# A change to a kernel

A Trainium2 kernel in raw Bass. Each change is traced through the code before it is run; then its result is given, and at the end why.

## The inputs

From the reference program:

~~~python
kernel_name = 'mk_recurrent_d1_jaxref_r8_4fe92c'
~~~

The reference program's inputs, by name, type and shape:

~~~text
L0_attn_x: float32 [8, 512, 128]
L0_attn_uv_w: float32 [128, 256]
L0_attn_o_w: float32 [128, 128]
L0_attn_rpe_pos_w: float32 [1, 32]
L0_attn_rpe_ln_w: float32 [3, 32]
L0_attn_rpe_ln_b: float32 [3, 32]
L0_attn_rpe_fc_w: float32 [3, 32, 32]
L0_attn_rpe_out_ln_w: float32 [32]
L0_attn_rpe_out_ln_b: float32 [32]
L0_attn_rpe_out_w: float32 [32, 128]
L0_ffn_W1: float32 [8, 128, 512]
L0_ffn_b1: float32 [8, 512]
L0_ffn_W2: float32 [8, 512, 128]
L0_ffn_b2: float32 [8, 128]
L0_ffn_Wr: float32 [128, 8]
L0_ffn_br: float32 [8]
L0_ffn_gamma: float32 [128]
L0_ffn_beta: float32 [128]
~~~

## The kernel

This version passes the check below. Parts that the changes do not touch are left out, as marked.

~~~python
from contextlib import ExitStack
import numpy as np
import concourse.bass as bass
from concourse import mybir
ALU = mybir.AluOpType
ACT = mybir.ActivationFunctionType
AX = mybir.AxisListType.X
F32 = mybir.dt.float32
F32R = mybir.dt.float32r
U32 = mybir.dt.uint32
P = 128
B, S, D = 8, 512, 128
E, F, TOPK = 8, 512, 2
R, L = 32, 3
NT = S // P
NC = S // 2 // P
KC = S // P
LC = S // P
FC = F // P
RG = P // R
PW = 2 * S // RG
GB = 4
HT = TOPK * FC
EPS = 1e-5
GAMMA = 0.99
LAYER_AT = [3, 6, 8, 10]
STEPS = 13
ROUTER_AT = B
LAGS_AT = 0
SPECTRUM_AT = [2, 3, 4, 5]
FORTH_AT = [7, 9, 11, 13, 30, 32, 34, 36]
BACK_AT = [16, 18, 20, 22, 39, 41, 43, 45]
YT_AT = [14, 17, 24, 33, 40, 48, 56]
S_AT = [19, 21, 25, 28, 42, 46, 52, 59]
TANH_AT = [18, 21, 27, 36, 43, 51, 59]
DVE_JOBS = [
    ("w2", 0), ("w2", 1), ("products", 0), ("products", 1), ("w2", 2), ("products", 2),
    ("products", 3), ("sum", 0), ("split", 4), ("norm", 0), ("conv", 0), ("sum", 1), ("split", 5),
    ("norm", 1), ("conv", 1), ("w2", 3), ("result", 0), ("conv", 2), ("split", 6), ("result", 1),
    ("conv", 3), ("split", 7), ("sum", 2), ("w2", 4), ("norm", 2), ("result", 2),
    ("products", 4), ("products", 5), ("w2", 5), ("sum", 3), ("products", 6), ("norm", 3),
    ("products", 7), ("result", 3), ("conv", 4), ("sum", 4), ("conv", 5), ("norm", 4),
    ("w2", 6), ("conv", 6), ("result", 4), ("conv", 7), ("sum", 5), ("w2", 7), ("norm", 5),
    ("result", 5), ("sum", 6), ("norm", 6), ("result", 6), ("sum", 7), ("norm", 7), ("result", 7)]
POOL_JOBS = [
    ("w1", 0), ("cs", 0), ("w1", 1), ("spectrum", 0), ("w1", 2), ("fold", 4), ("spectrum", 1), ("fold", 5),
    ("spectrum", 2), ("spectrum", 3), ("root", 0), ("affine", 0), ("w1", 3), ("root", 1), ("fold", 6),
    ("affine", 1), ("fold", 7), ("w1", 4), ("root", 2), ("affine", 2),
    ("spectrum", 4), ("w1", 5), ("spectrum", 5), ("root", 3), ("spectrum", 6), ("affine", 3),
    ("spectrum", 7), ("w1", 6), ("root", 4), ("affine", 4), ("w1", 7), ("root", 5), ("affine", 5),
    ("root", 6), ("affine", 6), ("root", 7), ("affine", 7)]
STORES = [[], [], [0], [1, 2], [3], [4], [5], [6, 7]]
RELOADS = [[0, 1, 2, 3], [], [4], [5, 6], [7], [], [], []]
def shape_tables():
    k = (np.arange(S) + 0.5) * (2 * np.pi / (2 * S))
    n = S / 2 - 0.5 - np.arange(S // 2)
    cs = np.stack([np.cos(np.outer(n, k)), np.sin(np.outer(n, k))])
    fwd = cs.reshape(2, NC, P, S).transpose(2, 1, 0, 3)
    inv = cs.transpose(2, 0, 1).reshape(KC, P, 2, S // 2).transpose(1, 0, 2, 3)
    lag = np.arange(S)
    decay = GAMMA ** lag / S * np.where(lag == 0, 0.5, 1.0)
    al = np.stack([np.cos(np.outer(lag, k)), -np.sin(np.outer(lag, k))]) * decay[None, :, None]
    al = al.reshape(2, LC, P, S).transpose(2, 1, 0, 3)
    same = np.kron(np.eye(RG), np.ones((R, R)))
    sign = np.zeros((P, 4))
    for g, (even, odd) in enumerate([(0, 1), (2, 3), (0, 1), (2, 3)]):
        sign[g * R:(g + 1) * R, even] = 1
        sign[g * R:(g + 1) * R, odd] = 1 if g < 2 else -1
    c128 = np.concatenate([np.eye(P), same, sign], axis=1)
    rep = np.tile(np.eye(R), (1, RG))
    half = np.arange(PW)
    pos = np.stack([half, half + PW, -half, -half - PW])
    mask4 = np.kron(np.eye(RG), np.ones((1, R)))
    c4 = np.concatenate([pos, mask4], axis=1)
    c8 = np.concatenate([np.tile(np.arange(E), (B, 1)), np.eye(B), np.ones((B, P))], axis=1)
    f = np.float32
    c32 = np.zeros((R, P + PW + P))
    c32[:, 0:P] = rep
    c32[0:RG, P:] = c4
    wide = np.zeros((P, c128.shape[1] + c8.shape[1]))
    wide[:, 0:c128.shape[1]] = c128
    wide[0:B, c128.shape[1]:] = c8
    return {"fwd": fwd.reshape(P, -1).astype(f), "inv": inv.reshape(P, -1).astype(f),
            "lag": al.reshape(P, -1).astype(f), "c128": wide.astype(f), "c32": c32.astype(f)}
def build(nc, x, uv_w, o_w, pos_w, ln_w, ln_b, fc_w, out_ln_w, out_ln_b, out_w,
          W1, b1, W2, b2, Wr, br, gamma, beta, t_fwd, t_inv, t_lag, t_c128, t_c32, out):
    with ExitStack() as ctx:
        def sb(name, shape, dt=F32):
            return ctx.enter_context(nc.sbuf_tensor(name, shape, dt))
        def sem(name):
            return ctx.enter_context(nc.semaphore(name))
        NX = NR = 4
# ... lines 93 to 99 left out
        pm_hi = sb("pm_hi", [P, 2, NC, GB, D], F32R)
        pm_lo = sb("pm_lo", [P, 2, NC, GB, D], F32R)
        Y = sb("Y", [P, KC, 2, GB, D])
        prod = sb("prod", [P, 4, GB, D])
        A_sb = sb("A_sb", [P, KC, 2, D])
        cs_hi = sb("cs_hi", [P, NC, 2, S], F32R)
        cs_lo = sb("cs_lo", [P, NC, 2, S], F32R)
# ... lines 107 to 110 left out
        w2_s = sb("w2_s", [P, 2, TOPK, FC, D])
        NH = 4
        h_ring = sb("h_ring", [P, NH, S])
        O_sb = sb("O_sb", [P, 2, S // 2])
        conv = sb("conv", [P, S])
        NY = 3
# ... lines 117 to 149 left out
        b1_sel = sb("b1_sel", [P, FC, TOPK, B])
        b2_mix = sb("b2_mix", [P, B])
        cw_all = sb("cw_all", [P, TOPK, B])
# ... lines 153 to 155 left out
        root = sb("root", [P, 8])
        layer_var = sb("layer_var", [P, 8])
        layer_r = sb("layer_r", [P, 8])
        def flat(t):
            return t.rearrange("p a b -> p (a b)")
# ... lines 161 to 171 left out
        y0, y1 = flat(yb[:, 0]), flat(yb[:, 1])
        fcow, rep = y0[0:R, 0:L * R + D], c32[:, 0:P]
        rows8, l0 = y0[0:8, 384:384 + R], y0[0:RG, 416:416 + R]
        rows32, L0 = y1[0:8, 0:P], y1[0:RG, P:2 * P]
        fcc = y1[:, 256:256 + L * R].rearrange("p (l j) -> p l j", l=L)
        fmean, lmean, l0c = y1[:, 384:384 + L], y1[0:RG, 400:402], y1[0:RG, 416:416 + R]
        ident, same, sign = c128[:, 0:P], c128[:, P:2 * P], c128[:, 2 * P:2 * P + 4]
        pos, mask4 = c32[0:RG, P:P + PW], c32[0:RG, P + PW:]
        c8 = c128[0:B, 2 * P + 4:]
        nmax, esum, gap, e1, cw = rx[:, 1:2], rx[:, 2:3], rx[:, 4:5], rx[:, 5:6], cw_sb[:]
        xR_hi, xR_lo = (w1_x[:, 1].rearrange("p j (r n) -> p (j r) n", r=2) for w1_x in (w1_hi, w1_lo))
        iota8, ident8, ones8 = c8[:, 0:E], c8[:, E:E + B], c8[:, E + B:E + B + P]
        bank = [ctx.enter_context(nc.psum_tensor(f"bank{n}", [P, 512], F32)) for n in range(8)]
        T_PS = bank[0:2] + bank[6:8]
        H_PS = bank[0:2]
        U_PS = OUT_PS = bank[2]
        V_PS = EO_PS = bank[3]
        R_PS = S_PS = bank[4]
        Q_PS = YT_PS = bank[5]
        RT_PS, PICK_PS = bank[0:2]
        A_PS = V_RI = bank[6:8]
# ... lines 193 to 219 left out
            sem("xmean_done"), sem("logit_ps"), sem("nmax_done"), sem("exp_done"), sem("gap_done"),
            sem("exp2_done"))
        idx_done, pick_done, pickT_ps, pickT_done, sel_ps, sel_done = (
            sem("idx_done"), sem("pick_done"), sem("pickT_ps"), sem("pickT_done"), sem("sel_ps"),
            sem("sel_done"))
        w1_hi_done, w1_split, w2_scaled = sem("w1_hi_done"), sem("w1_split"), sem("w2_scaled")
        h_ps, h_done, w2_mm = sem("h_ps"), sem("h_done"), sem("w2_mm")
        yT_done, y_ps, y_read = sem("yT_done"), sem("y_ps"), sem("y_read")
        rstd_done = sem("rstd_done")
        xn2_done, z_done, zg_done, th_done = sem("xn2_done"), sem("z_done"), sem("zg_done"), sem("th_done")
        s_ps, s_read, res_done = sem("s_ps"), sem("s_read"), sem("res_done")
        vre_ps, vim_ps, vre_read, vim_read, Y_done = (
            sem("vre_ps"), sem("vim_ps"), sem("vre_read"), sem("vim_read"), sem("Y_done"))
# ... lines 233 to 237 left out
        def bcast(ap, shape):
            return ap.broadcast_to(list(shape))
        @block.sync
        def _(sp):
            def load_x(n):
                if n >= NX and n < B:
                    sp.wait_ge(xn_done, n - NX + 1)
                sp.dma_start(x_ring[:, n % NX], x_v[n]).then_inc(x_in[n % NX], 16)
            def reload_x(b):
                if b >= NX:
                    sp.wait_ge(out_done[b % NX], 16)
                sp.dma_start(x_ring[:, b % NX], x_v[b]).then_inc(x_in[b % NX], 16)
            load_x(0)
            load_x(1)
            sp.dma_start(uvw, uv_w).then_inc(uvw_in, 16)
            for b in range(2, NX):
                load_x(b)
            for b in range(NX, B):
                load_x(b)
            for dst, src in ((wr_sb[:], Wr), (br8, br.partition_broadcast(B)),
                             (b1_sb, b1), (b2_sb[:], b2)):
                sp.dma_start(dst, src).then_inc(late_in, 16)
            sp.dma_start(cs_raw, t_fwd).then_inc(cs_in, 16)
            sp.dma_start(Y[:].rearrange("p a r b d -> p (a r b d)"), t_lag).then_inc(lag_in, 16)
            sp.wait_ge(idx_done, 1)
            chosen = {}
            def fetch_w1(b):
                if b >= 1:
                    sp.wait_ge(w1_split, TOPK * b)
                for j in range(TOPK):
                    chosen[b, j] = sp.value_load(idx[b:b + 1, j:j + 1], min_val=0, max_val=E - 1)
                    sp.dma_start(w1_raw[:, j, :], W1[bass.ds(chosen[b, j], 1), :, :]
                                 .rearrange("e d f -> d (e f)")).then_inc(w1_in, 16)
            def fetch_w2(b):
                if b >= 2:
                    sp.wait_ge(w2_mm, HT * (b - 1))
                for j in range(TOPK):
                    e = sp.value_load(idx[b:b + 1, j:j + 1], min_val=0, max_val=E - 1)
                    sp.dma_start(w2_s[:, b % 2, j], w2_v[bass.ds(e, 1), :, :, :]
                                 .rearrange("e p c d -> p (e c) d")).then_inc(w2_in[b % 2], 16)
            fetch_w1(0)
            fetch_w2(0)
            for dst, src in ((ow_sb[:], o_w), (gam[:], gamma.partition_broadcast(P)),
                             (bet[:], beta.partition_broadcast(P))):
                sp.dma_start(dst, src).then_inc(last_in, 16)
            sp.wait_ge(xn_done, B)
            for b in range(B):
                if b + 1 < B:
                    fetch_w1(b + 1)
                    fetch_w2(b + 1)
                for n in STORES[b]:
                    sp.wait_ge(res_done, n + 1)
                    sp.dma_start(out_v[n], x_ring[:, n % NX]).then_inc(out_done[n % NX], 16)
                for n in RELOADS[b]:
                    reload_x(n)
                if b == 0:
                    sp.wait_ge(cs_split, 1)
                    sp.dma_start(inv_sb[:].rearrange("p a r i -> p (a r i)"), t_inv).then_inc(inv_in, 16)
            for n in range(NX):
                sp.wait_ge(out_done[n], 16 * (B // NX))
        @block.scalar
        def _(act_e):
# ... lines 300 to 309 left out
            def xn_hi(b):
                act_e.wait_ge(xT_ps, b + 1)
                nc.scalar.activation(xT_hi[:, b, :], T_PS[b % NR][:], ACT.Copy,
                                     accum_out=xsum[:, b:b + 1]).then_inc(xhi_done, 1)
                if b >= NR:
                    act_e.wait_ge(v_ps, b - NR + 1)
                nc.scalar.activation(xR_hi[:, b % NR], T_PS[b % NR][:, S - 1:S // 2 - 1:-1],
                                     ACT.Copy).then_inc(xrev_done, 1)
            def layer_square(n):
                act_e.wait_ge(hc_ps, n + 1)
                nc.scalar.activation(sq, R_PS[:, 0:PW], ACT.Square).then_inc(sq_done, 1)
                nc.scalar.activation(hc, R_PS[:, 0:PW], ACT.Copy).then_inc(hc_done, 1)
            def layer_silu(n):
                scale, bias = (n, L + n) if n < L else (2 * L, 2 * L + 1)
                act_e.wait_ge(nrm_done, n + 1)
                nc.scalar.activation(act, nrm, ACT.Silu, bias=lnT[:, bias:bias + 1],
                                     scale=lnT[:, scale:scale + 1]).then_inc(act_done, 1)
            def router_exponentials():
                act_e.wait_ge(nmax_done, 1)
                nc.scalar.activation(ex[:], logit[:], ACT.Exp, bias=nmax,
                                     accum_out=esum).then_inc(exp_done, 1)
                act_e.wait_ge(gap_done, 1)
                nc.scalar.activation(e1, gap, ACT.Exp).then_inc(exp2_done, 1)
            def silu_uv(b):
                act_e.wait_ge(u_ps, b + 1)
                nc.scalar.activation(uT[:, b, :], U_PS[:], ACT.Silu).then_inc(u_done, 1)
                act_e.wait_ge(v_ps, b + 1)
                if b >= GB:
                    act_e.wait_ge(pm_done, b - GB + 1)
                nc.scalar.activation(vt[:, b % GB].rearrange("p r c d -> p (r c d)"), V_PS[:],
                                     ACT.Silu).then_inc(v_done, 1)
            for b in range(STEPS):
                if b - 1 in LAYER_AT:
                    layer_square(LAYER_AT.index(b - 1))
                if 1 <= b <= B:
                    xn_hi(b - 1)
                if 3 <= b < B + 3:
                    silu_uv(b - 3)
                if b - 2 in LAYER_AT:
                    layer_silu(LAYER_AT.index(b - 2))
                if b == ROUTER_AT + 1:
                    router_exponentials()
                    act_e.wait_ge(cs_in, 16)
                    nc.scalar.activation(cs_hi[:].rearrange("p c r k -> p (c r k)"), cs_raw,
                                         ACT.Copy).then_inc(cs_hi_done, 1)
            def lag_rows():
                act_e.wait_ge(teto_ps, 1)
                for n in range(2):
                    nc.scalar.activation(teto[:, n].rearrange("p q d -> p (q d)"),
                                         A_PS[n][:], ACT.Copy).then_inc(teto_done, 1)
            def filter_read():
                act_e.wait_ge(A_ps, 1)
                for m in range(2):
                    nc.scalar.activation(A_sb[:, 2 * m:2 * m + 2].rearrange("p a r d -> p (a r d)"),
                                         A_PS[m][:], ACT.Copy).then_inc(A_done, 1)
            def w1_upper(b):
                act_e.wait_ge(w1_in, 16 * TOPK * (b + 1))
                if b == 1:
                    act_e.wait_ge(v_ps, B)
                if b >= 2:
                    act_e.wait_ge(h_ps, HT * (b - 1))
                for j in range(TOPK):
                    nc.scalar.activation(w1_hi[:, b % 2, j], w1_raw[:, j], ACT.Copy).then_inc(w1_hi_done, 1)
            def gelu(n):
                b, j, c = n // HT, n % HT // FC, n % FC
                act_e.wait_ge(h_ps, n + 1)
                if n >= NH:
                    act_e.wait_ge(w2_mm, n - NH + 1)
                nc.scalar.activation(h_ring[:, n % NH], H_PS[n % 2][:], ACT.Gelu,
                                     bias=b1_sel[:, c, j, b:b + 1]).then_inc(h_done, 1)
            def experts_out(b):
                act_e.wait_ge(w2_mm, HT * (b + 1))
                if b >= NY:
                    act_e.wait_ge(y_ps, b - NY + 1)
                nc.scalar.activation(yT[:, b % NY], OUT_PS[:], ACT.Identity,
                                     bias=b2_mix[:, b:b + 1]).then_inc(yT_done, 1)
            def odd_part(b):
                act_e.wait_ge(eo_ps, b + 1)
                if b >= 2:
                    act_e.wait_ge(eo_read, b - 1)
                nc.scalar.activation(O_sb[:, b % 2], EO_PS[:, S // 2:S], ACT.Copy).then_inc(O_done, 1)
            def gate_tanh(b):
                act_e.wait_ge(zg_done, b + 1)
                if b >= 2:
                    act_e.wait_ge(res_done, b - 1)
                nc.scalar.activation(th[:, b % 2], zb[:, b % 2], ACT.Tanh, scale=0.5).then_inc(th_done, 1)
            w1_upper(0)
            act_e.wait_ge(sel_done, 1)
            for b in range(B):
                if b >= 1:
                    experts_out(b - 1)
                for i in range(HT):
                    n = HT * b + i
                    gelu(n)
                    if i == 0 and b + 1 < B:
                        w1_upper(b + 1)
                    if n == LAGS_AT + 1:
                        lag_rows()
                    if n == SPECTRUM_AT[-1] + 1:
                        filter_read()
                    if n - 1 in BACK_AT:
                        odd_part(BACK_AT.index(n - 1))
                    if n in TANH_AT:
                        gate_tanh(TANH_AT.index(n))
            experts_out(B - 1)
            gate_tanh(B - 1)
        @block.gpsimd
        def _(pool):
            steps = [0]
            def step(ins):
                steps[0] += 1
                ins.then_inc(pool_step, 1)
                pool.wait_ge(pool_step, steps[0])
            def inverse_root(out_r, var, n):
                step(nc.gpsimd.tensor_scalar(root[:, 0:n], var, EPS, None, ALU.add))
                return nc.gpsimd.tensor_tensor(out_r, root[:, 0:n], minus_half[:, 0:n], ALU.pow)
            def gate_root(b):
                pool.wait_ge(ystats_done, b + 1)
                pool.wait_ge(*((rstd_done, B) if b == 0 else (yrstd_done, b)))
                inverse_root(yrstd[:], ymv[:, :, 1], NT).then_inc(yrstd_done, 1)
            def layer_root(n):
                pool.wait_ge(varT_done, n + 1)
                if n >= 1:
                    pool.wait_ge(layer_r_done, n)
                nc.gpsimd.tensor_tensor(layer_r[:], layer_var[:], minus_half[:], ALU.pow).then_inc(
                    layer_r_done, 1)
            def rows_root(b):
                pool.wait_ge(stats_done, b + 1)
                if b >= 1:
                    pool.wait_ge(rstd_done, b)
                inverse_root(rstd[:, b], mv[:, b, :, 1], NT).then_inc(rstd_done, 1)
            def fold(b):
                pool.wait_ge(v_done, b + 1)
                if b >= 2:
                    pool.wait_ge(pm_split, b - 1)
                nc.gpsimd.tensor_tensor(pm[:, b % 2, 0], vt[:, b % GB, 0], vt[:, b % GB, 1], ALU.add)
                nc.gpsimd.tensor_tensor(pm[:, b % 2, 1], vt[:, b % GB, 0], vt[:, b % GB, 1],
                                        ALU.subtract).then_inc(pm_done, 1)
            def spectrum(q):
                pool.wait_ge(vim_read, q + 1)
                if q == KC:
                    pool.wait_ge(eo_ps, GB)
                nc.gpsimd.tensor_tensor(Y[:, q % KC, 0], prod[:, 0], prod[:, 2], ALU.subtract)
                nc.gpsimd.tensor_tensor(Y[:, q % KC, 1], prod[:, 1], prod[:, 3],
                                        ALU.add).then_inc(Y_done, 1)
            def w1_lower(b):
                for j in range(TOPK):
                    pool.wait_ge(w1_hi_done, TOPK * b + j + 1)
                    nc.gpsimd.tensor_tensor(w1_lo[:, b % 2, j], w1_raw[:, j], w1_hi[:, b % 2, j],
                                            ALU.subtract).then_inc(w1_split, 1)
            def gate_affine(b):
                if b == 0:
# ... lines 462 to 468 left out
            def cs_lower():
                pool.wait_ge(cs_hi_done, 1)
                nc.gpsimd.tensor_tensor(cs_lo[:].rearrange("p c r k -> p (c r k)"), cs_raw,
                                        cs_hi[:].rearrange("p c r k -> p (c r k)"),
                                        ALU.subtract).then_inc(cs_split, 1)
            step(nc.gpsimd.memset(minus_half[:], -0.5))
            for b in range(STEPS):
                if b < B:
                    rows_root(b)
                if 5 <= b < GB + 5:
                    fold(b - 5)
                if b - 1 in LAYER_AT:
                    layer_root(LAYER_AT.index(b - 1))
            jobs = {"w1": w1_lower, "spectrum": spectrum, "fold": fold, "root": gate_root,
                    "affine": gate_affine}
            for what, n in POOL_JOBS:
                if what == "cs":
                    cs_lower()
                else:
                    jobs[what](n)
        @block.vector
        def _(dve):
            steps = [0]
            def step(ins):
                steps[0] += 1
                ins.then_inc(dve_step, 1)
                dve.wait_ge(dve_step, steps[0])
            def row_stats(src, st, out_mv):
                for t in range(NT):
                    last = nc.vector.bn_stats(st[:, t], src[:, t])
                step(last)
                for t in range(NT):
                    last = nc.vector.bn_aggr(out_mv[:, t], st[:, t])
                return last
            def x_stats(b):
                dve.wait_ge(x_in[b % NX], 16 * (b // NX + 1))
                if b >= 1:
                    dve.wait_ge(stats_done, b)
                row_stats(x_ring[:, b % NX], stats, mv[:, b]).then_inc(stats_done, 1)
# ... lines 508 to 519 left out
                    last = nc.vector.tensor_scalar(yb[:, b % 2, t], x_ring[:, b % NX, t],
                                                   mv[:, b, t, 0:1], rstd[:, b, t:t + 1],
                                                   ALU.subtract, ALU.mult)
                last.then_inc(xn2_done, 1)
            def w2_scale(b):
                dve.wait_ge(w2_in[b % 2], 16 * TOPK * (b // 2 + 1))
                for j in range(TOPK):
                    last = nc.vector.tensor_scalar(w2_s[:, b % 2, j], w2_s[:, b % 2, j],
                                                   cw_all[:, j, b:b + 1], None, ALU.mult)
                last.then_inc(w2_scaled, 1)
            def xn_lo(b):
                dve.wait_ge(xrev_done, b + 1)
                nc.vector.tensor_tensor(xT_lo[:, b, :], T_PS[b % NR][:], xT_hi[:, b, :],
                                        ALU.subtract)
                if b >= NR:
                    dve.wait_ge(v_ps, b - NR + 1)
                nc.vector.tensor_tensor(xR_lo[:, b % NR], T_PS[b % NR][:, S - 1:S // 2 - 1:-1],
                                        xR_hi[:, b % NR], ALU.subtract).then_inc(xlo_done, 1)
            def split_fold(b):
                dve.wait_ge(pm_done, b + 1)
                if b == GB:
                    dve.wait_ge(vim_ps, KC)
                step(nc.vector.tensor_copy(pm_hi[:, :, :, b % GB, :], pm[:, b % 2]))
                nc.vector.tensor_tensor(pm_lo[:, :, :, b % GB, :], pm[:, b % 2],
                                        pm_hi[:, :, :, b % GB, :], ALU.subtract).then_inc(pm_split, 1)
            def layer_eps(n):
                dve.wait_ge(var_ps, n + 1)
                nc.vector.tensor_scalar(layer_var[:], Q_PS[:, 0:8], EPS, None, ALU.add).then_inc(varT_done, 1)
            def layer_spread(n):
                dve.wait_ge(layer_r_done, n + 1)
                nc.vector.tensor_copy(root_b.rearrange("p (q j) -> p q j", j=R),
                                      bcast(layer_r[:].unsqueeze(2), [P, 8, R])).then_inc(root_b_done, 1)
            def layer_norm(n):
                dve.wait_ge(root_ps, n + 1)
                dve.wait_ge(hc_done, n + 1)
                nc.vector.tensor_tensor(nrm, Q_PS[:, PW:2 * PW], hc, ALU.mult).then_inc(nrm_done, 1)
# ... lines 556 to 579 left out
            def router_mean():
                dve.wait_ge(xhi_done, B)
                nc.vector.tensor_scalar(xmean[:], xsum[:], 1.0 / S, None, ALU.mult).then_inc(xmean_done, 1)
            def router_logits():
                dve.wait_ge(logit_ps, 1)
                step(nc.vector.tensor_tensor(logit[:], RT_PS[0:B, 0:E], br8, ALU.add))
                step(nc.vector.tensor_reduce(rx[:, 0:1], logit[:], AX, ALU.max))
                nc.vector.tensor_scalar(nmax, rx[:, 0:1], -1.0, None, ALU.mult).then_inc(nmax_done, 1)
# ... lines 588 to 608 left out
            def router_picks():
                dve.wait_ge(pickT_ps, 1)
                nc.vector.tensor_copy(selT[:].rearrange("e q b -> e (q b)"),
                                      RT_PS[0:E, 64:64 + 3 * B]).then_inc(pickT_done, 1)
                dve.wait_ge(sel_ps, 1)
                n1 = FC * TOPK * B
                o = 64 + n1
                nc.vector.tensor_copy(b1_sel[:].rearrange("p c j b -> p (c j b)"), PICK_PS[:, 64:64 + n1])
                nc.vector.tensor_copy(b2_mix[:], PICK_PS[:, o:o + B])
                nc.vector.tensor_copy(cw_all[:].rearrange("p j b -> p (j b)"),
                                      PICK_PS[:, o + B:o + 3 * B]).then_inc(sel_done, 1)
# ... lines 620 to 687 left out
            def gate_norm(b):
                dve.wait_ge(yrstd_done, b + 1)
                for t in range(NT):
                    last = nc.vector.tensor_scalar(zb[:, b % 2, t], yb[:, b % 2, t], ymv[:, t, 0:1],
                                                   yrstd[:, t:t + 1], ALU.subtract, ALU.mult)
                last.then_inc(z_done, 1)
            def result(b):
                w = th[:, b % 2]
                dve.wait_ge(th_done, b + 1)
# ... lines 697 to 699 left out
                nc.vector.tensor_tensor(w, S_PS[:].rearrange("p (t d) -> p t d", t=NT), w,
                                        ALU.mult).then_inc(s_read, 1)
                dve.wait_ge(s_read, b + 1)
                nc.vector.scalar_tensor_tensor(out=x_ring[:, b % NX], in0=w, scalar=0.5,
                                               in1=x_ring[:, b % NX], op0=ALU.mult,
                                               op1=ALU.add).then_inc(res_done, 1)
            jobs = {"w2": w2_scale, "products": products, "conv": convolved, "split": split_fold,
                    "sum": gate_sum, "norm": gate_norm, "result": result}
            for what, n in DVE_JOBS:
                jobs[what](n)
        @block.tensor
        def _(pe):
            def three(out_ps, w_hi, w_lo, m_hi, m_lo, start=True, stop=True):
                nc.tensor.matmul(out_ps, w_hi, m_hi, start=start, stop=False)
                nc.tensor.matmul(out_ps, w_hi, m_lo, start=False, stop=False)
                return nc.tensor.matmul(out_ps, w_lo, m_hi, start=False, stop=stop)
# ... lines 716 to 724 left out
            def project(b):
                pe.wait_ge(xlo_done, b + 1)
                if b == 0:
                    pe.wait_ge(uvw_split, 1)
                if b >= 1:
                    pe.wait_ge(u_done, b)
                three(U_PS[:], uvw_hi[:, 0:D], uvw_lo[:, 0:D], xT_hi[:, b], xT_lo[:, b]).then_inc(u_ps, 1)
                if b >= 1:
                    pe.wait_ge(v_done, b)
                for r in range(2):
                    for c in range(NC):
                        rows = slice(c * P, (c + 1) * P)
                        hi, lo = (xT_hi[:, b, rows], xT_lo[:, b, rows]) if r == 0 else \
                            (xR_hi[:, b % NR, rows], xR_lo[:, b % NR, rows])
                        o = (r * NC + c) * D
                        last = three(V_PS[:, o:o + D], hi, lo,
                                     uvw_hi[:, D:2 * D], uvw_lo[:, D:2 * D])
                last.then_inc(v_ps, 1)
            def layer_product(n):
                if n == 0:
                    pe.wait_ge(rpe_ready, 2)
                    nc.tensor.matmul(R_PS[:, 0:PW], L0, pos, start=True, stop=True).then_inc(hc_ps, 1)
                else:
                    pe.wait_ge(act_done, n)
                    nc.tensor.matmul(R_PS[:, 0:PW], fc_bd[:, n - 1].rearrange("p g j -> p (g j)"), act,
                                     start=True, stop=True).then_inc(hc_ps, 1)
            def layer_variance(n):
                pe.wait_ge(sq_done, n + 1)
                for cc in range(2):
                    last = nc.tensor.matmul(Q_PS[:, cc * RG:(cc + 1) * RG], sq[:, cc * P:(cc + 1) * P],
                                            same32[:, 0:P:R], start=True, stop=True)
                last.then_inc(var_ps, 1)
            def layer_root_back(n):
                pe.wait_ge(root_b_done, n + 1)
                for cc in range(2):
                    last = nc.tensor.transpose(Q_PS[:, PW + cc * P:PW + (cc + 1) * P],
                                               root_b[:, cc * P:(cc + 1) * P], ident)
                last.then_inc(root_ps, 1)
            def even_odd_lags():
                pe.wait_ge(act_done, L + 1)
                for cc in range(2):
                    last = nc.tensor.matmul(A_PS[cc][:], act[:, cc * P:(cc + 1) * P],
                                            ow_v.rearrange("p q d -> p (q d)"), start=True, stop=True)
                last.then_inc(teto_ps, 1)
            def filter_spectrum(kc):
                if kc == 0:
                    pe.wait_ge(teto_done, 2)
                    pe.wait_ge(lag_in, 16)
                for ri in range(2):
                    o = (kc % 2) * 2 * D + ri * D
                    for lc in range(LC):
                        last = nc.tensor.matmul(A_PS[kc // 2][:, o:o + D],
                                                lag_sb[:, lc, ri, kc * P:(kc + 1) * P],
                                                teto[:, lc % 2, 2 * (lc // 2) + ri],
                                                start=(lc == 0), stop=(lc == LC - 1))
                if kc == KC - 1:
                    last.then_inc(A_ps, 1)
            def router_logits():
                pe.wait_ge(xmean_done, 1)
                pe.wait_ge(late_in, 16 * 4)
                pe.wait_ge(xlo_done, 6)
                nc.tensor.matmul(RT_PS[0:B, 0:E], xmean[:], wr_sb[:], start=True, stop=True).then_inc(logit_ps, 1)
            def router_picks():
                pe.wait_ge(pick_done, 1)
                for q in range(3):
                    last = nc.tensor.transpose(RT_PS[0:E, 64 + q * B:64 + (q + 1) * B], onehot[:, q], ident8)
                last.then_inc(pickT_ps, 1)
                pe.wait_ge(pickT_done, 1)
                picks = selT[:, 0:TOPK].rearrange("e j b -> e (j b)")
                w = TOPK * B
                for c in range(FC):
                    nc.tensor.matmul(PICK_PS[:, 64 + c * w:64 + (c + 1) * w], b1_sb[:, c * P:(c + 1) * P], picks,
                                     start=True, stop=True)
                o = 64 + FC * w
                nc.tensor.matmul(PICK_PS[:, o:o + B], b2_sb[:], selT[:, 2], start=True, stop=True)
                nc.tensor.matmul(PICK_PS[:, o + B:o + B + w], ones8, diag[:].rearrange("b j c -> b (j c)"),
                                 start=True, stop=True).then_inc(sel_ps, 1)
            for b in range(STEPS):
                if 1 <= b <= B:
                    transpose_x(b - 1)
                if b == LAYER_AT[0]:
                    pe.wait_ge(rpe_ready, 1)
                    nc.tensor.transpose(R_PS[:, 0:8], rows32, ident[0:8, 0:8])
                    nc.tensor.matmul(R_PS[:, P:P + L * R + D], rep, fcow, start=True,
                                     stop=True).then_inc(rpe_pe, 1)
                if b == ROUTER_AT + 2:
                    router_picks()
                if b - 1 in LAYER_AT:
                    layer_variance(LAYER_AT.index(b - 1))
                if b - 2 in LAYER_AT:
                    layer_root_back(LAYER_AT.index(b - 2))
                if 3 <= b < B + 3:
                    project(b - 3)
                if b == ROUTER_AT:
                    router_logits()
                if b in LAYER_AT:
                    layer_product(LAYER_AT.index(b))
            def hidden(n):
                b, j, c = n // HT, n % HT // FC, n % FC
                if n % FC == 0:
                    pe.wait_ge(w1_split, n // FC + 1)
                if n >= 2:
                    pe.wait_ge(h_done, n - 1)
                col = slice(c * P, (c + 1) * P)
                three(H_PS[n % 2][:], w1_hi[:, b % 2, j, col], w1_lo[:, b % 2, j, col],
                      xT_hi[:, b], xT_lo[:, b]).then_inc(h_ps, 1)
            def expert_out(n):
                b, i = n // HT, n % HT
                if i == 0:
                    pe.wait_ge(w2_scaled, b + 1)
                    if b >= 1:
                        pe.wait_ge(yT_done, b)
                pe.wait_ge(h_done, n + 1)
                nc.tensor.matmul(OUT_PS[:], w2_s[:, b % 2, i // FC, i % FC], h_ring[:, n % NH],
                                 start=(i == 0), stop=(i == HT - 1)).then_inc(w2_mm, 1)
            def transform(q):
                kc = q % KC
                if q == 0:
                    pe.wait_ge(cs_split, 1)
                    pe.wait_ge(A_done, 2)
                if kc == 0:
                    pe.wait_ge(pm_split, GB * (q // KC + 1))
                for ri, (done, read) in enumerate(((vre_ps, vre_read), (vim_ps, vim_read))):
                    if q >= 1:
                        pe.wait_ge(read, q)
                    for c in range(NC):
                        col = slice(kc * P, (kc + 1) * P)
                        last = three(V_RI[ri][:], cs_hi[:, c, ri, col], cs_lo[:, c, ri, col],
                                     pm_hi[:, ri, c].rearrange("p b d -> p (b d)"),
                                     pm_lo[:, ri, c].rearrange("p b d -> p (b d)"),
                                     start=(c == 0), stop=(c == NC - 1))
                    last.then_inc(done, 1)
            def transform_back(b):
                pe.wait_ge(Y_done, KC * (b // GB + 1))
                if b == 0:
                    pe.wait_ge(inv_in, 16)
                if b >= 1:
                    pe.wait_ge(eo_read, b)
                for ri in range(2):
                    for kc in range(KC):
                        last = nc.tensor.matmul(EO_PS[:, ri * S // 2:(ri + 1) * S // 2],
                                                Y[:, kc, ri, b % GB], inv_sb[:, kc, ri],
                                                start=(kc == 0), stop=(kc == KC - 1))
                last.then_inc(eo_ps, 1)
            def transpose_y(b):
                pe.wait_ge(yT_done, b + 1)
                if b >= 1:
                    pe.wait_ge(y_read, b)
                for t in range(NT):
                    last = nc.tensor.transpose(YT_PS[:, t * P:(t + 1) * P],
                                               yT[:, b % NY, t * P:(t + 1) * P], ident)
                last.then_inc(y_ps, 1)
            def mixed(b):
                pe.wait_ge(conv_done, b + 1)
                if b == 0:
                    pe.wait_ge(last_in, 16 * 3)
                if b >= 1:
                    pe.wait_ge(s_read, b)
                for t in range(NT):
                    last = nc.tensor.matmul(S_PS[:, t * P:(t + 1) * P], uT[:, b, t * P:(t + 1) * P],
                                            ow_sb[:], start=True, stop=True)
                last.then_inc(s_ps, 1)
            pe.wait_ge(sel_done, 1)
            pe.wait_ge(v_done, B)
            for b in range(B):
                hidden(HT * b)
                for i in range(HT):
                    if i + 1 < HT:
                        hidden(HT * b + i + 1)
                    expert_out(HT * b + i)
                    n = HT * b + i
                    if n == LAGS_AT:
                        even_odd_lags()
                    if n in SPECTRUM_AT:
                        filter_spectrum(SPECTRUM_AT.index(n))
                    if n in FORTH_AT:
                        transform(FORTH_AT.index(n))
                    if n in BACK_AT:
                        transform_back(BACK_AT.index(n))
                    if n in YT_AT:
                        transpose_y(YT_AT.index(n))
                    if n in S_AT:
                        mixed(S_AT.index(n))
            transpose_y(B - 1)
NAMES = ["L0_attn_x", "L0_attn_uv_w", "L0_attn_o_w", "L0_attn_rpe_pos_w", "L0_attn_rpe_ln_w",
         "L0_attn_rpe_ln_b", "L0_attn_rpe_fc_w", "L0_attn_rpe_out_ln_w", "L0_attn_rpe_out_ln_b",
         "L0_attn_rpe_out_w", "L0_ffn_W1", "L0_ffn_b1", "L0_ffn_W2", "L0_ffn_b2", "L0_ffn_Wr",
         "L0_ffn_br", "L0_ffn_gamma", "L0_ffn_beta"]
def kernel(**inputs):
    import concourse.bacc as bacc
    from concourse.bass_utils import run_bass_kernel_spmd
# ... lines 916 to 918 left out
    args = [nc.dram_tensor(n, a.shape, mybir.dt.from_np(a.dtype), kind="ExternalInput").ap()
            for n, a in arrays.items()]
    args.append(nc.dram_tensor("out_0_dram", (B, S, D), F32, kind="ExternalOutput").ap())
# ... lines 922 to 925 left out
~~~

## The check

Each version is built for the chip and then run in the instruction-level simulator with its race detector on. The run must end, and the outputs must be finite and agree with the reference within bounds. A version can fail by a data race, a semaphore race, a deadlock, NaN or inf, wrong values, a read of memory that it has not written, or a refusal by the build. The simulator fills memory that was never written with NaN and refuses most reads of bytes that still belong to an earlier tile. The race detector takes semaphore waits and drains, with what follows from them, as order. Queue order serves between TensorE's matmuls and transposes, except in the row-tile case below; on another engine it does not order a compute instruction's write after an earlier compute instruction's read, whatever the distance. It also counts as data races, when nothing orders them, two engines on one PSUM bank and 32-partition quadrant, reads included; two matmuls from different row tiles of one tiling mode into one bank and quadrant; and two Pool instructions in which different Q7 cores both read or both write the same 16 partitions, the cores being counted from each operand's start partition. A wait on an engine's compute instruction covers its earlier compute instructions. Most reads of SBUF or PSUM bytes last written under another tensor's name are refused, padding included.

## Change 1, to the kernel above

~~~diff
--- before.py
+++ after.py
@@ -23,34 +23,41 @@
 HT = TOPK * FC
 EPS = 1e-5
 GAMMA = 0.99
-LAYER_AT = [3, 6, 8, 10]
-STEPS = 13
+LAYER_AT = [2, 5, 8, 10]
+STEPS = 11
 ROUTER_AT = B
-LAGS_AT = 0
-SPECTRUM_AT = [2, 3, 4, 5]
-FORTH_AT = [7, 9, 11, 13, 30, 32, 34, 36]
-BACK_AT = [16, 18, 20, 22, 39, 41, 43, 45]
-YT_AT = [14, 17, 24, 33, 40, 48, 56]
-S_AT = [19, 21, 25, 28, 42, 46, 52, 59]
-TANH_AT = [18, 21, 27, 36, 43, 51, 59]
+VARIANCE_AT, ROOT_AT, LAGS_AT = 0, 2, 4
+SPECTRUM_AT = [6, 7, 8, 9]
+FORTH_AT = [11, 13, 15, 17, 30, 32, 34, 36]
+BACK_AT = [20, 22, 24, 26, 39, 43, 47, 63]
+YT_AT = [14, 18, 25, 33, 41, 49, 57]
+S_AT = [23, 25, 28, 30, 42, 46, 54, 63]
+TANH_AT = [20, 24, 30, 38, 45, 53, 61]
+SPLIT_FROM = 5
 DVE_JOBS = [
-    ("w2", 0), ("w2", 1), ("products", 0), ("products", 1), ("w2", 2), ("products", 2),
-    ("products", 3), ("sum", 0), ("split", 4), ("norm", 0), ("conv", 0), ("sum", 1), ("split", 5),
-    ("norm", 1), ("conv", 1), ("w2", 3), ("result", 0), ("conv", 2), ("split", 6), ("result", 1),
-    ("conv", 3), ("split", 7), ("sum", 2), ("w2", 4), ("norm", 2), ("result", 2),
-    ("products", 4), ("products", 5), ("w2", 5), ("sum", 3), ("products", 6), ("norm", 3),
-    ("products", 7), ("result", 3), ("conv", 4), ("sum", 4), ("conv", 5), ("norm", 4),
-    ("w2", 6), ("conv", 6), ("result", 4), ("conv", 7), ("sum", 5), ("w2", 7), ("norm", 5),
-    ("result", 5), ("sum", 6), ("norm", 6), ("result", 6), ("sum", 7), ("norm", 7), ("result", 7)]
+    ("w2", 0), ("eps", 3), ("spread", 3), ("layer", 3), ("w2", 1), ("products", 0), ("products", 1),
+    ("w2", 2), ("sum", 0), ("products", 2), ("norm", 0),
+    ("products", 3), ("sum", 1), ("split", 4), ("conv", 0), ("norm", 1), ("split", 5),
+    ("result", 0), ("conv", 1), ("w2", 3), ("split", 6), ("conv", 2), ("result", 1), ("sum", 2),
+    ("conv", 3), ("norm", 2), ("split", 7), ("result", 2), ("w2", 4),
+    ("products", 4), ("products", 5), ("sum", 3), ("products", 6), ("norm", 3),
+    ("products", 7), ("w2", 5), ("result", 3),
+    ("h", 40), ("conv", 4), ("h", 41), ("sum", 4), ("h", 42), ("h", 43), ("norm", 4), ("h", 44),
+    ("conv", 5), ("h", 45), ("w2", 6), ("h", 46), ("result", 4), ("h", 47), ("h", 48), ("conv", 6),
+    ("h", 49), ("h", 50), ("sum", 5), ("h", 51), ("w2", 7), ("norm", 5), ("h", 52), ("h", 53), ("h", 54),
+    ("result", 5), ("h", 55), ("h", 56), ("h", 57), ("h", 58), ("sum", 6), ("h", 59), ("norm", 6),
+    ("h", 60), ("h", 61), ("h", 62), ("result", 6), ("h", 63),
+    ("sum", 7), ("conv", 7), ("norm", 7), ("result", 7)]
 POOL_JOBS = [
-    ("w1", 0), ("cs", 0), ("w1", 1), ("spectrum", 0), ("w1", 2), ("fold", 4), ("spectrum", 1), ("fold", 5),
-    ("spectrum", 2), ("spectrum", 3), ("root", 0), ("affine", 0), ("w1", 3), ("root", 1), ("fold", 6),
-    ("affine", 1), ("fold", 7), ("w1", 4), ("root", 2), ("affine", 2),
+    ("w1", 0), ("layer", 3), ("w1", 1), ("cs", 0), ("w1", 2), ("fold", 4), ("fold", 5),
+    ("spectrum", 0), ("spectrum", 1), ("root", 0), ("affine", 0),
+    ("spectrum", 2), ("w1", 3), ("spectrum", 3), ("root", 1), ("affine", 1), ("fold", 6),
+    ("w1", 4), ("fold", 7), ("root", 2), ("affine", 2),
     ("spectrum", 4), ("w1", 5), ("spectrum", 5), ("root", 3), ("spectrum", 6), ("affine", 3),
     ("spectrum", 7), ("w1", 6), ("root", 4), ("affine", 4), ("w1", 7), ("root", 5), ("affine", 5),
     ("root", 6), ("affine", 6), ("root", 7), ("affine", 7)]
-STORES = [[], [], [0], [1, 2], [3], [4], [5], [6, 7]]
-RELOADS = [[0, 1, 2, 3], [], [4], [5, 6], [7], [], [], []]
+STORES = [[], [], [], [0, 1], [2, 3], [4], [5], [6, 7]]
+RELOADS = [[0, 1, 2, 3], [], [], [4, 5], [6, 7], [], [], []]
 def shape_tables():
     k = (np.arange(S) + 0.5) * (2 * np.pi / (2 * S))
     n = S / 2 - 0.5 - np.arange(S // 2)
@@ -175,6 +182,10 @@
         rows32, L0 = y1[0:8, 0:P], y1[0:RG, P:2 * P]
         fcc = y1[:, 256:256 + L * R].rearrange("p (l j) -> p l j", l=L)
         fmean, lmean, l0c = y1[:, 384:384 + L], y1[0:RG, 400:402], y1[0:RG, 416:416 + R]
+        h_hi, h_lo = (t[:].rearrange("p a c b d -> p (a c b d)").rearrange("p (n s) -> p n s", n=NH)
+                      for t in (pm_hi, pm_lo))
+        w2_hi, w2_lo = (t[:].rearrange("p c r k -> p (c r k)")
+                        .rearrange("p (a j c d) -> p a j c d", a=2, j=TOPK, c=FC) for t in (cs_hi, cs_lo))
         ident, same, sign = c128[:, 0:P], c128[:, P:2 * P], c128[:, 2 * P:2 * P + 4]
         pos, mask4 = c32[0:RG, P:P + PW], c32[0:RG, P + PW:]
         c8 = c128[0:B, 2 * P + 4:]
@@ -223,7 +234,8 @@
             sem("idx_done"), sem("pick_done"), sem("pickT_ps"), sem("pickT_done"), sem("sel_ps"),
             sem("sel_done"))
         w1_hi_done, w1_split, w2_scaled = sem("w1_hi_done"), sem("w1_split"), sem("w2_scaled")
-        h_ps, h_done, w2_mm = sem("h_ps"), sem("h_done"), sem("w2_mm")
+        h_ps, h_done, h_hi_done, h_split, w2_mm = (
+            sem("h_ps"), sem("h_done"), sem("h_hi_done"), sem("h_split"), sem("w2_mm"))
         yT_done, y_ps, y_read = sem("yT_done"), sem("y_ps"), sem("y_read")
         rstd_done = sem("rstd_done")
         xn2_done, z_done, zg_done, th_done = sem("xn2_done"), sem("z_done"), sem("zg_done"), sem("th_done")
@@ -341,6 +353,8 @@
             for b in range(STEPS):
                 if b - 1 in LAYER_AT:
                     layer_square(LAYER_AT.index(b - 1))
+                if b == ROUTER_AT + 1:
+                    router_exponentials()
                 if 1 <= b <= B:
                     xn_hi(b - 1)
                 if 3 <= b < B + 3:
@@ -348,7 +362,6 @@
                 if b - 2 in LAYER_AT:
                     layer_silu(LAYER_AT.index(b - 2))
                 if b == ROUTER_AT + 1:
-                    router_exponentials()
                     act_e.wait_ge(cs_in, 16)
                     nc.scalar.activation(cs_hi[:].rearrange("p c r k -> p (c r k)"), cs_raw,
                                          ACT.Copy).then_inc(cs_hi_done, 1)
@@ -377,6 +390,11 @@
                     act_e.wait_ge(w2_mm, n - NH + 1)
                 nc.scalar.activation(h_ring[:, n % NH], H_PS[n % 2][:], ACT.Gelu,
                                      bias=b1_sel[:, c, j, b:b + 1]).then_inc(h_done, 1)
+                if b >= SPLIT_FROM:
+                    if n == HT * SPLIT_FROM:
+                        act_e.wait_ge(vim_ps, KC * B // GB)
+                    nc.scalar.activation(h_hi[:, n % NH], H_PS[n % 2][:], ACT.Gelu,
+                                         bias=b1_sel[:, c, j, b:b + 1]).then_inc(h_hi_done, 1)
             def experts_out(b):
                 act_e.wait_ge(w2_mm, HT * (b + 1))
                 if b >= NY:
@@ -395,23 +413,24 @@
                 nc.scalar.activation(th[:, b % 2], zb[:, b % 2], ACT.Tanh, scale=0.5).then_inc(th_done, 1)
             w1_upper(0)
             act_e.wait_ge(sel_done, 1)
-            for b in range(B):
-                if b >= 1:
-                    experts_out(b - 1)
-                for i in range(HT):
-                    n = HT * b + i
+            layer_square(L)
+            for n in range(HT * B + 2):
+                if n < HT * B:
                     gelu(n)
-                    if i == 0 and b + 1 < B:
-                        w1_upper(b + 1)
-                    if n == LAGS_AT + 1:
-                        lag_rows()
-                    if n == SPECTRUM_AT[-1] + 1:
-                        filter_read()
-                    if n - 1 in BACK_AT:
-                        odd_part(BACK_AT.index(n - 1))
-                    if n in TANH_AT:
-                        gate_tanh(TANH_AT.index(n))
-            experts_out(B - 1)
+                    if n % HT == 0 and n // HT + 1 < B:
+                        w1_upper(n // HT + 1)
+                if n % HT == 1 and n >= HT:
+                    experts_out(n // HT - 1)
+                if n - 2 == ROOT_AT:
+                    layer_silu(L)
+                if n - 2 == LAGS_AT:
+                    lag_rows()
+                if n - 2 == SPECTRUM_AT[-1]:
+                    filter_read()
+                if n - 2 in BACK_AT:
+                    odd_part(BACK_AT.index(n - 2))
+                if n in TANH_AT:
+                    gate_tanh(TANH_AT.index(n))
             gate_tanh(B - 1)
         @block.gpsimd
         def _(pool):
@@ -479,7 +498,7 @@
                     fold(b - 5)
                 if b - 1 in LAYER_AT:
                     layer_root(LAYER_AT.index(b - 1))
-            jobs = {"w1": w1_lower, "spectrum": spectrum, "fold": fold, "root": gate_root,
+            jobs = {"w1": w1_lower, "layer": layer_root, "spectrum": spectrum, "fold": fold, "root": gate_root,
                     "affine": gate_affine}
             for what, n in POOL_JOBS:
                 if what == "cs":
@@ -523,10 +542,30 @@
                 last.then_inc(xn2_done, 1)
             def w2_scale(b):
                 dve.wait_ge(w2_in[b % 2], 16 * TOPK * (b // 2 + 1))
-                for j in range(TOPK):
-                    last = nc.vector.tensor_scalar(w2_s[:, b % 2, j], w2_s[:, b % 2, j],
-                                                   cw_all[:, j, b:b + 1], None, ALU.mult)
+                if b == 0:
+                    dve.wait_ge(sel_done, 1)
+                if b < SPLIT_FROM:
+                    for j in range(TOPK):
+                        last = nc.vector.tensor_scalar(w2_s[:, b % 2, j], w2_s[:, b % 2, j],
+                                                       cw_all[:, j, b:b + 1], None, ALU.mult)
+                else:
+                    if b == SPLIT_FROM:
+                        dve.wait_ge(vim_ps, KC * B // GB)
+                    for j in range(TOPK):
+                        last = nc.vector.tensor_scalar(w2_hi[:, b % 2, j], w2_s[:, b % 2, j],
+                                                       cw_all[:, j, b:b + 1], None, ALU.mult)
+                    step(last)
+                    for j in range(TOPK):
+                        last = nc.vector.scalar_tensor_tensor(
+                            out=w2_lo[:, b % 2, j], in0=w2_s[:, b % 2, j], scalar=cw_all[:, j, b:b + 1],
+                            in1=w2_hi[:, b % 2, j], op0=ALU.mult, op1=ALU.subtract)
                 last.then_inc(w2_scaled, 1)
+            def h_lower(n):
+                dve.wait_ge(h_hi_done, n - HT * SPLIT_FROM + 1)
+                if n == HT * SPLIT_FROM:
+                    dve.wait_ge(vim_ps, KC * B // GB)
+                nc.vector.tensor_tensor(h_lo[:, n % NH], h_ring[:, n % NH], h_hi[:, n % NH],
+                                        ALU.subtract).then_inc(h_split, 1)
             def xn_lo(b):
                 dve.wait_ge(xrev_done, b + 1)
                 nc.vector.tensor_tensor(xT_lo[:, b, :], T_PS[b % NR][:], xT_hi[:, b, :],
@@ -703,7 +742,8 @@
                 nc.vector.scalar_tensor_tensor(out=x_ring[:, b % NX], in0=w, scalar=0.5,
                                                in1=x_ring[:, b % NX], op0=ALU.mult,
                                                op1=ALU.add).then_inc(res_done, 1)
-            jobs = {"w2": w2_scale, "products": products, "conv": convolved, "split": split_fold,
+            jobs = {"w2": w2_scale, "eps": layer_eps, "spread": layer_spread, "layer": layer_norm,
+                    "h": h_lower, "products": products, "conv": convolved, "split": split_fold,
                     "sum": gate_sum, "norm": gate_norm, "result": result}
             for what, n in DVE_JOBS:
                 jobs[what](n)
@@ -807,8 +847,6 @@
                     nc.tensor.transpose(R_PS[:, 0:8], rows32, ident[0:8, 0:8])
                     nc.tensor.matmul(R_PS[:, P:P + L * R + D], rep, fcow, start=True,
                                      stop=True).then_inc(rpe_pe, 1)
-                if b == ROUTER_AT + 2:
-                    router_picks()
                 if b - 1 in LAYER_AT:
                     layer_variance(LAYER_AT.index(b - 1))
                 if b - 2 in LAYER_AT:
@@ -817,6 +855,8 @@
                     project(b - 3)
                 if b == ROUTER_AT:
                     router_logits()
+                if b == ROUTER_AT + 2:
+                    router_picks()
                 if b in LAYER_AT:
                     layer_product(LAYER_AT.index(b))
             def hidden(n):
@@ -825,6 +865,8 @@
                     pe.wait_ge(w1_split, n // FC + 1)
                 if n >= 2:
                     pe.wait_ge(h_done, n - 1)
+                if n - 2 >= HT * SPLIT_FROM:
+                    pe.wait_ge(h_hi_done, n - 1 - HT * SPLIT_FROM)
                 col = slice(c * P, (c + 1) * P)
                 three(H_PS[n % 2][:], w1_hi[:, b % 2, j, col], w1_lo[:, b % 2, j, col],
                       xT_hi[:, b], xT_lo[:, b]).then_inc(h_ps, 1)
@@ -835,8 +877,15 @@
                     if b >= 1:
                         pe.wait_ge(yT_done, b)
                 pe.wait_ge(h_done, n + 1)
-                nc.tensor.matmul(OUT_PS[:], w2_s[:, b % 2, i // FC, i % FC], h_ring[:, n % NH],
-                                 start=(i == 0), stop=(i == HT - 1)).then_inc(w2_mm, 1)
+                j, c = i // FC, i % FC
+                if b < SPLIT_FROM:
+                    nc.tensor.matmul(OUT_PS[:], w2_s[:, b % 2, j, c], h_ring[:, n % NH],
+                                     start=(i == 0), stop=(i == HT - 1)).then_inc(w2_mm, 1)
+                else:
+                    pe.wait_ge(h_split, n - HT * SPLIT_FROM + 1)
+                    three(OUT_PS[:], w2_hi[:, b % 2, j, c], w2_lo[:, b % 2, j, c],
+                          h_hi[:, n % NH], h_lo[:, n % NH],
+                          start=(i == 0), stop=(i == HT - 1)).then_inc(w2_mm, 1)
             def transform(q):
                 kc = q % KC
                 if q == 0:
@@ -886,26 +935,30 @@
                 last.then_inc(s_ps, 1)
             pe.wait_ge(sel_done, 1)
             pe.wait_ge(v_done, B)
-            for b in range(B):
-                hidden(HT * b)
-                for i in range(HT):
-                    if i + 1 < HT:
-                        hidden(HT * b + i + 1)
-                    expert_out(HT * b + i)
-                    n = HT * b + i
-                    if n == LAGS_AT:
-                        even_odd_lags()
-                    if n in SPECTRUM_AT:
-                        filter_spectrum(SPECTRUM_AT.index(n))
-                    if n in FORTH_AT:
-                        transform(FORTH_AT.index(n))
-                    if n in BACK_AT:
-                        transform_back(BACK_AT.index(n))
-                    if n in YT_AT:
-                        transpose_y(YT_AT.index(n))
-                    if n in S_AT:
-                        mixed(S_AT.index(n))
+            hidden(0)
+            hidden(1)
+            for n in range(HT * B):
+                if n + 2 < HT * B:
+                    hidden(n + 2)
+                expert_out(n)
+                if n == VARIANCE_AT:
+                    layer_variance(L)
+                if n == ROOT_AT:
+                    layer_root_back(L)
+                if n == LAGS_AT:
+                    even_odd_lags()
+                if n in SPECTRUM_AT:
+                    filter_spectrum(SPECTRUM_AT.index(n))
+                if n in FORTH_AT:
+                    transform(FORTH_AT.index(n))
+                if n in BACK_AT:
+                    transform_back(BACK_AT.index(n))
+                if n in YT_AT:
+                    transpose_y(YT_AT.index(n))
+                if n in S_AT and n < HT * B - 1:
+                    mixed(S_AT.index(n))
             transpose_y(B - 1)
+            mixed(B - 1)
 NAMES = ["L0_attn_x", "L0_attn_uv_w", "L0_attn_o_w", "L0_attn_rpe_pos_w", "L0_attn_rpe_ln_w",
          "L0_attn_rpe_ln_b", "L0_attn_rpe_fc_w", "L0_attn_rpe_out_ln_w", "L0_attn_rpe_out_ln_b",
          "L0_attn_rpe_out_w", "L0_ffn_W1", "L0_ffn_b1", "L0_ffn_W2", "L0_ffn_b2", "L0_ffn_Wr",
~~~

### Trace

1. The diff, in order.
   - Constants: `LAYER_AT`, `STEPS` 13→11, the `*_AT` tables, `SPLIT_FROM = 5`, both job lists, `STORES`/`RELOADS`.
   - Views: `h_hi/h_lo` over `pm_hi/pm_lo`, `w2_hi/w2_lo` over `cs_hi/cs_lo`.
   - New semaphores `h_hi_done`, `h_split`.
   - ScalarE: `router_exponentials` moves earlier in step 9; a second Gelu into `h_hi` for b≥5; the main loop is flattened to 66 trips with layer 3 inside.
   - Pool: `("layer", 3)` becomes a job.
   - VectorE: `w2_scale` split path, `h_lower`, layer jobs.
   - TensorE: `router_picks` moves after `project`, `hidden` runs two ahead, `expert_out` uses `three`, layer 3 is placed at n=0 and 2, `mixed(7)` is last.

2. Shapes. `pm_hi` holds 2·2·4·128 = 2048 elements per partition, and h_hi is 4·512 = 2048. `cs_hi` holds 2·2·512 = 2048, and w2_hi is 2·2·4·128 = 2048. Both are F32R, so `three` gets the operand types it has elsewhere. A 512-column output fills one bank. The new VectorE operands are SBUF tensors starting at partition 0, and the second Gelu reads PSUM, which ScalarE may do.

3. Can the aliases overwrite live data? Each first user waits `vim_ps, KC * B // GB` = 8: `gelu(40)`, `w2_scale(5)` and `h_lower(40)`. The eighth `vim_ps` comes from `transform(7)` at n=36, whose `three` is the last reader of pm and cs data. The Skill's TensorE page says matmuls complete in program order, so earlier transforms are covered. Pool's read of `cs_hi` precedes `cs_split`, which TensorE waited for. The VectorE writes of pm_hi precede `pm_split`. The question closes.

4. Ring reuse. `gelu(44)` waits `w2_mm` ≥ 41. `expert_out(40)` waits `h_split` ≥ 1 and posts `w2_mm` only on the third matmul. Thus VectorE's read of h_ring[0] and TensorE's reads of h_hi[0], h_lo[0] are finished. `h_lower(44)` waits `h_hi_done` ≥ 5, which follows that wait. H_PS: `hidden(42)` waits `h_done` ≥ 41 and `h_hi_done` ≥ 1, both Gelus of n=40. At n=63 it waits 62 and 22, both for n=61. Closed.

5. w2 slots. `w2_scale(7)` rewrites w2_hi[1], read for b=5. It waits `w2_in[1]` at 128, whose last fetch waited `w2_mm` ≥ 48, the end of b=5. Inside one call, `step(last)` puts a completion wait between writing w2_hi and reading it. `cw_all` comes through `sel_done`. w2_s is re-fetched only after `w2_mm`, itself after `w2_scaled`. No gap remains.

6. Layer 3. Setup steps run 0..10, so steps 11 and 12, which carried layer 3's variance and root, are gone. `layer_product(3)` still runs at step 10. Then: ScalarE square before gelu(0); TensorE variance at n=0; VectorE eps; Pool `layer 3` after `w1 0`; VectorE spread; root_back at n=2; `layer 3` on VectorE; silu at ScalarE n=4 (`n - 2 == ROOT_AT`); lags at TensorE n=4; `lag_rows` at ScalarE n=6. gelu(4) needs hidden(4), issued at TensorE n=2 ahead of root_back; gelu(6) needs hidden(6), issued at n=4 ahead of the lags. No cycle. Spectrum at 6..9, `filter_read` at 11, and `transform(0)` at 11 waits `A_done` 2.

7. Banks 4 and 5. R_PS is bank 4, next used by `mixed(0)` at n=23; Q_PS is bank 5, next used by `transpose_y(0)` at n=14. ScalarE's reads of R_PS and VectorE's read of Q_PS both precede `nrm_done`, then `act_done` 4, which TensorE takes at n=4. Bank 0/1 before hidden(0), hidden(1): `sel_done` follows all VectorE reads of PICK_PS. Closed.

8. The moved router pieces. At step 9 `router_exponentials` precedes silu_uv(6). Its logits need TensorE step 8, after project(5), which needs `v_done` 5 from ScalarE step 7. `router_picks` at step 10 follows project(7), needing `v_done` 7 from silu_uv(6), after the exponentials. In the printed code no cycle appears. The VectorE step loop is not printed, so its internal order is unseen.

9. Does the flattened order hang around b=1..3? `expert_out(8)` waits `yT_done` 1, produced at ScalarE n=9; gelu(9) needs hidden(9), issued at TensorE n=7. At n=24: `expert_out(24)` needs `w2_scaled` 4; `w2 3` follows `conv 1`, needing odd_part(1) at ScalarE n=24, needing `eo_ps` 2 from TensorE n=22. There, `transform_back(1)` needs `conv 0`, from odd_part(0) at ScalarE n=22, whose gelu(22) has hidden(22) at n=20. `w1_upper(4)` at n=24 needs SP's b=3 fetch, before `STORES[3]`. Completes.

10. Middle stores. `STORES[3]` waits `res_done` 2; `result 1` needs tanh at 24 and mixed(1) at 25, all on weights of b≤4, fetched before that store in SP order. `STORES[4]` waits `res_done` 4; on VectorE `w2 5` precedes `result 3`, but its fetch precedes that store in SP order. `w1_upper(6)` at ScalarE n=40 waits for SP b=5, thus `result 3`, whose tanh was n=38. mixed(3) at 30 needs `s_read` 3 = `result 2`, whose tanh is at ScalarE n=30 and mixed(2) at 28. Completes.

11. Split phase. Jobs: h 40, conv 4, h 41, sum 4, h 42. `conv 4` needs odd_part(4) at ScalarE n=41, from `transform_back(4)` at 39; the accompanying experts_out(4) needs only `w2_mm` 40, after h 40. `sum 4` needs transpose_y(4) at 41, after h 41. mixed(5) at 46 needs `result 4`, after h 46 and `w2 6`, whose fetch precedes `STORES[5]`. mixed(6) at 54 needs `result 5`, after h 54 with tanh at 53. sum 6 follows h 58, and y_ps 7 comes at 57. No cycle.

12. End. At trip 65: experts_out(7) since 65%8=1, and odd_part(7) since 63 is in BACK_AT. TensorE then runs transpose_y(7) and mixed(7), the guard `n < HT * B - 1` having skipped S_AT's 63. All eight are issued once.

13. Same-engine reuse under the new VectorE order. `norm 2` rewrites zb[0] and `sum 2` can touch yb[0]; `result 0`, which waits `th_done` 1 behind norm(0), precedes both. `norm 7` follows `result 5`. `sum 1` follows `norm 0` with ymv shared; the printed `row_stats` has a `step` before its aggregation, whose wait covers earlier VectorE work. gate_sum's own lines are partly unseen.

14. Residue: convolved, gate_sum, products, and the lines placing `act`, `sq`, `hc` and the position steps are left out; they decide whether layer 3's later lifetime or layer 0 at step 2 touches something. No printed line shows a conflict.

15. Weighing: no fault is established. The riskiest new access is Gelu's write to `h_hi` over `pm_hi`, closed by `act_e.wait_ge(vim_ps, KC * B // GB)`, with reuse closed by `act_e.wait_ge(w2_mm, n - NH + 1)`. The forecast is a pass, with doubt left by the unseen aliases and VectorE setup.

Verdict before the run: it passes the check (chance of passing: 77 in 100).

### Result

The version passed the check.

## Why change 1 passed

A near version failed with a data race:

~~~text
RaceCondition: Single-core race (core 0)
READ(cw_all) without proper synchronization with prior op WRITE(cw_all) which is DVE instruction #167, but this READ is only synchronized with DVE instructions through #164.
Prior Instruction I-1467 : DVE TensorCopy out=[dt.float32@cw_all_set:[[16, 128], [1, 16]]] in=[dt.float32@bank1_set+136:[[512, 128], [1, 16]]]  update:S[sel_done]++1
[cut]
~~~

From that version to this one:

~~~diff
--- before.py
+++ after.py
@@ -543,4 +543,6 @@
             def w2_scale(b):
                 dve.wait_ge(w2_in[b % 2], 16 * TOPK * (b // 2 + 1))
+                if b == 0:
+                    dve.wait_ge(sel_done, 1)
                 if b < SPLIT_FROM:
                     for j in range(TOPK):
~~~

The break was easiest at the first read of `cw_all` in `w2_scale(0)`. VectorE writes it in `router_picks`, in the copy carrying `.then_inc(sel_done, 1)`, then reads it as a per-partition scalar. `w2_in` orders the weight fetch, not this copy.

Before the change, layer 3 likely ran on VectorE between the two: `layer_norm` waited `root_ps`, TensorE had waited `root_b_done`, and `layer_spread`, which posts it, came after the picks (that VectorE loop is not printed). With `STEPS = 11` and `("w2", 0)` ahead of `("eps", 3)`, that chain falls after the read.

Now `if b == 0:` / `dve.wait_ge(sel_done, 1)` restores the order. The near version lacks only those lines. Its message names the prior write, instruction #167, a copy into `cw_all` updating `sel_done`, and says the read is synchronized only through #164. That point is likely the `pickT_done` copy, reached through TensorE's `sel_ps`. The reading instruction is cut from the message; likely it is `w2_scale(0)`.

The deciding rule is from a skill page and the message: VectorE queue order does not make a read-after-write safe. The Trainium skill's VectorE page reports a `[P, 1]` scalar operand read stale on trn2 when the op just before wrote it with no semaphore between; there one intervening VectorE op removed it. This kernel on a chip: not run.

The trace in hindsight. The forecast was right. One clause of step 11 is false, without effect on the verdict: `w2_mm` 40 is posted by `expert_out(39)`, which waits for no `h_split`, so it does not come after h 40, and `experts_out(4)` also waits `y_ps` 2. Step 5 came nearest, with "`cw_all` comes through `sel_done`", but it spoke of slot reuse. No step noticed that moving layer 3 behind `("w2", 0)` removes an earlier ordering, nor quoted the new wait for b = 0; step 15 ranked the `h_hi` alias as riskiest instead. The simulator result settles, for the checker, the doubts in steps 8, 13 and 14, which rested on left-out VectorE lines and aliases, and the absence of a hang argued in steps 9 to 12.

To carry over. When work is moved out from between a VectorE write and a later VectorE read of a scalar operand, check whether the moved work's semaphore round trip ordered the pair, and look for a wait on the writer's own semaphore that replaces it.
